# A change to a kernel

A Trainium2 kernel in raw Bass. Each change is traced through the code before it is run; then its result is given, and at the end why.

## The inputs

From the reference program:

~~~python
kernel_name = 'mk_decoder_postln_d2_seqx_r8_cc5f71'
~~~

The reference program's inputs, by name, type and shape:

~~~text
x: float32 [32, 64, 128]
ctx_1024: float32 [32, 64, 128]
mask_1x1xSxS2_bk1: bool [1, 1, 64, 64]
L0_attn_Wq: float32 [128, 128]
L0_attn_bq: float32 [128]
L0_attn_Wk: float32 [128, 128]
L0_attn_bk: float32 [128]
L0_attn_Wv: float32 [128, 128]
L0_attn_bv: float32 [128]
L0_xattn_W_Q: float32 [128, 128]
L0_xattn_W_K: float32 [128, 128]
L0_xattn_W_V: float32 [128, 128]
L0_xattn_W_O: float32 [128, 128]
L0_ffn_gate_w: float32 [64, 128]
L0_ffn_w_gate: float32 [64, 96, 128]
L0_ffn_w_up: float32 [64, 96, 128]
L0_ffn_w_down: float32 [64, 128, 96]
L1_attn_wq: float32 [128, 128]
L1_attn_bq: float32 [128]
L1_attn_wk: float32 [128, 128]
L1_attn_bk: float32 [128]
L1_attn_wv: float32 [128, 128]
L1_attn_bv: float32 [128]
L1_attn_wo: float32 [128, 128]
L1_attn_bo: float32 [128]
L1_xattn_Wq: float32 [128, 128]
L1_xattn_bq: float32 [128]
L1_xattn_Wk: float32 [128, 128]
L1_xattn_bk: float32 [128]
L1_xattn_Wv: float32 [128, 128]
L1_xattn_bv: float32 [128]
L1_xattn_Wo: float32 [128, 128]
L1_xattn_bo: float32 [128]
L1_ffn_sg: float32 [352, 128]
L1_ffn_su: float32 [352, 128]
L1_ffn_sd: float32 [128, 352]
L1_ffn_rg: float32 [7, 352, 128]
L1_ffn_ru: float32 [7, 352, 128]
L1_ffn_rd: float32 [7, 128, 352]
L1_ffn_wr: float32 [7, 128]
L1_ffn_rb: float32 [7]
~~~

## The kernel

This version passes the check below. Parts that the changes do not touch are left out, as marked.

~~~python
from contextlib import ExitStack
import numpy as np
import concourse.bass as bass
from concourse import mybir
B, T, D, H = 32, 64, 128, 16
DK = D // H
NT = B * T
P = 128
NP = NT // P
G = 4
NC = NP // G
CW = G * P
# ... lines 13 to 20 left out
R1 = 7
# ... lines 22 to 37 left out
         "iota": 16, "moe_up": 16, "moe_upb": 16, "moe_down": 16, "ffn": 2 * 16}
SLOTS = 4 * CW
NBLOCK = R1 * 4
ROW = D + 2
MORE = R1
NTILE = NC + R1 + MORE
# ... lines 44 to 49 stand in the diff
def constants():
    c = {}
    c["ident"] = np.eye(P, dtype=np.float32)
    b, t = np.arange(P) // T, np.arange(P) % T
    same = b[:, None] == b[None, :]
    ok = same & (t[:, None] <= t[None, :])
# ... lines 56 to 73 left out
    c["count_to"] = np.repeat(np.arange(MORE)[None, :], P, 0).astype(np.float32)
# ... lines 75 to 87 left out
def build(nc, d, out, upto=6):
    ctx = ExitStack()
    with ctx:
        def sb(name, shape, dt=F32):
            return ctx.enter_context(nc.sbuf_tensor(name, shape, dt))
        sems = {}
        def S(name):
            if name not in sems:
                sems[name] = ctx.enter_context(nc.semaphore(name.replace(".", "_")))
            return sems[name]
        big = [ctx.enter_context(nc.psum_tensor(f"big{i}", [P, 1024], F32)) for i in range(2)]
# ... lines 99 to 117 left out
        stats = sb("stats", [P, NP, 6])
        mv = sb("mv", [P, NP, 2])
        veps = sb("veps", [P, NP])
        rstd = sb("rstd", [P, NP])
# ... lines 122 to 125 left out
        packed = {k: sb(k, [P, sum(n for _, n in cols)]) for k, cols in PACKS.items()}
        def place(k, name):
            at = 0
            for other, n in PACKS[k]:
                if other == name:
                    return packed[k][:, at:at + n]
                at += n
# ... lines 133 to 146 left out
        negm = sb("negm", [P, NP])
# ... lines 148 to 160 left out
        def masked(*at):
            return [pv(a, HH * CW).rearrange("p (m t) -> p m t", m=HH) for a in at]
# ... lines 163 to 184 left out
        hp = [rv(8384 + i * 1024, 1024).rearrange("p (c t) -> p c t", c=2) for i in range(3)]
        h_full = [pv(8384 + i * 1024 + 512, 512) for i in range(3)]
# ... lines 187 to 190 left out
        back = [flat_v[:, i * 2 * CW:(i + 1) * 2 * CW].rearrange("p (n r h) -> p n r h", r=2, n=G) for i in range(NC)]
# ... lines 192 to 244 left out
        LB = {"x0": (None,) * 4, "lin": tuple(f"L1_attn_b{c}" for c in "qkvo"),
              "x1": tuple(f"L1_xattn_b{c}" for c in "qkvo")}
        LAG = {"x0": 2, "x1": 2, "lin": 1}
        SEQ = ["a0", "x0", "moe", "lin", "x1", "ffn"][:upto]
        LAST = SEQ[-1]
        ORD = {L: n for n, L in enumerate(i for i in SEQ if i in attn_layers)}
        XORD = {L: n for n, L in enumerate(i for i in SEQ if i in ("x0", "x1"))}
        XG = {"a0": NC, "x0": NP // 2, "moe": NC, "lin": NP // 2, "x1": NP // 2, "ffn": NC}
        LN0 = {L: sum(XG[i] for i in SEQ[:SEQ.index(L)]) for L in SEQ}
        scaled = [i for i in SEQ if XG[i] == NC or i == "x1"]
        RS0 = {L: sum(XG[i] for i in scaled[:scaled.index(L)]) for L in scaled}
# ... lines 256 to 259 left out
        def xt_wait(eng, L, ch):
            Lb = before(L)
            eng.wait_ge(S("ln.xT_ready"), LN0[Lb] + (ch + 1) * XG[Lb] // NC)
# ... lines 263 to 273 left out
        NJ = NTILE * 3
        def chunk_of(n):
            return SHARED_AT.index(n) if n in SHARED_AT else None
        def nth(n):
            return ROUTED_AT.index(n) if n in ROUTED_AT else None
# ... lines 279 to 296 left out
        slot_of = {}
        turn = {"big": 0, "one": 0}
        rotate = {"big": [0, 1], "one": [0, 1, 2, 3]}
        def take(pe, kind, job, sem, count, at=None):
            n = len(rotate[kind])
            i = rotate[kind][turn[kind] % n] if at is None else at
            turn[kind] += at is None
            if (kind, i) in reader:
                pe.wait_ge(S(reader[kind, i][0]), reader[kind, i][1])
            reader[kind, i] = (sem, count)
            slot_of[job] = (big if kind == "big" else one)[i]
            return slot_of[job]
        @block.tensor
        def _(pe):
# ... lines 311 to 313 left out
            def a0():
# ... lines 315 to 344 left out
                for ch in range(NC):
                    pe.wait_ge(S("a0.e_ready"), ch + 1)
                    o = take(pe, "one", ("a0.sum", ch), "a0.rinv", ch + 1)
                    mm(o[:, 0:G], cst["same_batch"], rsum[:, ch * G:ch * G + G], start=True, stop=True).then_inc(S("a0.sum_psum"), 1)
# ... lines 349 to 357 left out
            def xTr(L, g):
# ... lines 359 to 361 left out
                pe.wait_ge(S("ln.x_ready"), LN0[L] + g + 1)
# ... lines 363 to 365 left out
                last.then_inc(S("ln.xT_psum"), 1)
            def proj(L, c, ch, src):
                w = W[LW[L]["qk".index(c)]]
                o = take(pe, "one", (L, c, ch), f"{L}.{c}_out", ch + 1)
                mm(o[:], w, src[:, ch * CW:ch * CW + CW], start=True, stop=True).then_inc(S(f"{L}.{c}_psum"), 1)
            def vjob(L, ch, src):
                o = take(pe, "one", (L, "v", ch), "attn.v_out", NC * ORD[L] + ch + 1)
                for i in range(G):
                    for u in range(2):
                        at = batch_at(ch * G + i, u)
# ... lines 376 to 396 left out
            def attention(L):
                lin = L == "lin"
                src = xT if lin else ctxT
# ... lines 400 to 422 left out
                def scores(r):
# ... lines 424 to 432 left out
                    for half, u in tiles4:
                        at = batch_at(r, u)
# ... lines 435 to 481 left out
                for i in steps(L):
# ... lines 483 to 509 left out
                    if now:
                        pv = take(pe, "one", (L, "pv", e), "attn.o_raw", done(L, e))
# ... lines 512 to 515 left out
                    at = e if lin else i
                    if at in (2, 4):
                        queries(L, at // 2 + 1)
                    if (e + 1) % 2 == 0 and 0 <= (e + 1) // 2 < NC:
                        vjob(L, (e + 1) // 2, src)
# ... lines 521 to 528 left out
            def turn_keys(c):
                pe.wait_ge(S("moe.sel"), c + 1)
                o = take(pe, "one", ("moe.kT", c), "moe.keys", c + 1)
                for i in range(G):
                    for u in range(2):
                        r = slice(T * u, T * u + T)
# ... lines 535 to 537 left out
            def moe():
                turn_keys(NC - 1)
                pe.wait_ge(S("moe.listed"), NC)
                o = take(pe, "one", "moe.both", "moe.best", 1)
# ... lines 542 to 546 left out
                o = take(pe, "one", "moe.tok", "moe.toks", 1)
# ... lines 548 to 551 left out
                def tokens_turned(g):
                    if g == 0:
                        for half, name in enumerate(("moe.xg_first", "moe.xg0")):
                            o = take(pe, "one", ("moe.xd", 0, half), "moe.xdT", half + 1)
# ... lines 556 to 560 left out
                    o = take(pe, "one", ("moe.xd", g), "moe.xdT", g + 2)
# ... lines 562 to 565 left out
                def hidden(q):
# ... lines 567 to 570 left out
                    for g in (4 * q, 4 * q + 2):
                        pe.wait_ge(S("moe.xdT"), q + 2 if g else 1)
                        o = take(pe, "one", ("moe.h", g), "moe.h", g // 2 + 1)
# ... lines 574 to 579 left out
                def hidden_turned(g):
                    pe.wait_ge(S("moe.h"), 2 * g + 2)
                    o = take(pe, "one", ("moe.ht", g), "moe.hT", g + 1)
# ... lines 583 to 585 left out
                def lower(g):
                    if g == 0:
                        ldone("moe_down")
                    elif g == 2:
                        pe.wait_ge(S("ld_moe_down2"), 16)
                    pe.wait_ge(S("moe.hT"), g + 1)
                    o = take(pe, "one", ("moe.y", g), "moe.yf", g + 1)
# ... lines 593 to 598 left out
                def back_to_tokens(b):
# ... lines 600 to 602 left out
                    if q == 0:
                        if ch % 2 == 0:
                            take(pe, "big", ("moe.o2", ch // 2), "ln.summed", LN0["moe"] + ch + 2)
# ... lines 606 to 645 left out
            def route(c):
                pe.wait_ge(S("ffn.sofar"), c + 1)
                o = take(pe, "one", ("ffn.pos", c), "ffn.row", c + 1)
                t = slice(c * G, c * G + G)
                mm(o[:, 0:G * R1], upperb[:], selb[:, t, :].rearrange("p n e -> p (n e)"), start=True, stop=False)
                mm(o[:, 0:G * R1], onesb[:], sofar[:, t, :].rearrange("p n e -> p (n e)"), start=False, stop=True).then_inc(S("ffn.pos_psum"), 1)
            def passes(o, weights, data, start, stop):
                for i, (a_, b_) in enumerate(PASSES):
# ... lines 654 to 656 left out
            def count():
                pe.wait_ge(S("ffn.all_sofar"), 1)
                o = take(pe, "one", "ffn.count", "ffn.flag", 1)
                mm(o[:, 0:R1], onesb[:], sofar[:, NP, :], start=True, stop=True).then_inc(S("ffn.count_psum"), 1)
            def turn_in(n):
                k = nth(n)
                pe.wait_ge(S(f"ffn.xg{k % 2}"), 16 * (k // 2 + 1))
                o = take(pe, "one", ("ffn.x", n), "ffn.xs_low", n + 1, at=2)
                for i in range(G):
                    last = nc.tensor.transpose(o[:, i * P:i * P + P], xin[k % 2][:, i, 0:D], cst["ident"])
                last.then_inc(S("ffn.x_psum"), 1)
            def down(j):
                n, c = j // 3, j % 3
                k, e = CUTS[c][1], weights_of(n)
                if c == 0:
                    take(pe, "one", ("ffn.acc", n), "ffn.acc_sb", n + 1, at=n % 2)
# ... lines 673 to 679 stand in the diff
                passes(slot_of["ffn.acc", n][:], w, [hp[c][0:k, i, :] for i in range(2)], c == 0, c == 2).then_inc(S("ffn.d_psum"), 1)
            def turn_back(n):
                pe.wait_ge(S("ffn.acc_sb"), n + 1)
                o = take(pe, "one", ("ffn.yt", n), *(("ffn.shared", chunk_of(n) + 1) if n in SHARED_AT else ("ffn.y_out", nth(n) + 1)), at=3)
                for i in range(G):
                    last = nc.tensor.transpose(o[:, i * P:i * P + P], acc[:, i * P:i * P + P], cst["ident"])
                last.then_inc(S("ffn.yt_psum"), 1)
            def unit(j):
                n, c = j // 3, j % 3
                if j < NJ:
# ... lines 690 to 694 left out
                    o = take(pe, "big", ("ffn.gu", j), "ffn.gu_read", j + 1)
# ... lines 696 to 705 left out
                if c == 2 and n == NTILE - 1:
                    turn_back(n - 1)
            def ffn():
                route(NC - 1)
                for j in range(3, NJ + 2):
                    unit(j)
# ... lines 712 to 723 stand in the diff
                        last = mm(o[:, g % 2 * 512:g % 2 * 512 + 512], cst["ident"], back[g][:, :, r, :], start=False, stop=r == 1, skip_group_check=True)
                    last.then_inc(S("ffn.sum_psum"), 1)
            def context_keys(L, chunks):
                for ch in chunks:
                    proj(L, "k", ch, ctxT)
            for L in SEQ:
# ... lines 730 to 735 left out
                elif L == "moe":
                    moe()
                elif L == "ffn":
# ... lines 739 to 743 left out
        def dve_ln_a(dve, link, L, g, src, n):
            t = slice(g * n, g * n + n)
            if src is not None:
                nc.vector.tensor_tensor(s[:, t, :], src, (s if L in ("lin", "x1") else x)[:, t, :], ALU.add).then_inc(S("ln.summed"), 1)
            dve.wait_ge(S("ln.summed"), LN0[L] + g + 1)
            for i in range(n):
                last = nc.vector.bn_stats(stats[:, g * n + i, :], s[:, g * n + i, :])
            link(last)
            for i in range(n):
                last = nc.vector.bn_aggr(mv[:, g * n + i, :], stats[:, g * n + i, :])
            last.then_inc(S("ln.stats"), 1)
        def dve_ln_b(dve, L, g, n):
            dve.wait_ge(S("ln.rstd"), RS0[L] + g + 1)
            for k in range(g * n, g * n + n):
                last = nc.vector.tensor_scalar(x[:, k, :], s[:, k, :], mv[:, k, 0:1], rstd[:, k:k + 1], ALU.subtract, ALU.mult)
            last.then_inc(S("ln.x_ready"), 1)
        @block.vector
        def _(dve):
            chain = [0]
            def link(ins):
                chain[0] += 1
                ins.then_inc(S("dve_chain"), 1)
                dve.wait_ge(S("dve_chain"), chain[0])
            v = nc.vector
            def a0():
                for ch in range(NC):
                    cs = slice(ch * CW, ch * CW + CW)
                    dve.wait_ge(S("a0.k_psum"), ch + 1)
                    v.tensor_scalar(kT0[:, cs], slot_of["a0.k", ch][:], bcol["L0_attn_bk"], None, ALU.add).then_inc(S("a0.k_out"), 1)
                    dve.wait_ge(S("a0.v_psum"), ch + 1)
                    v.tensor_tensor(v0[:, cs].rearrange("p (g d) -> p g d", g=G), slot_of["a0.v", ch][:].rearrange("p (g d) -> p g d", g=G),
                                    brow["L0_attn_bv"].unsqueeze(1).to_broadcast([P, G, D]), ALU.add).then_inc(S("a0.v_out"), 1)
                for ch in range(NC):
                    cs = slice(ch * CW, ch * CW + CW)
                    dve.wait_ge(S("a0.s_psum"), ch + 1)
                    v.tensor_tensor(sm0[:, cs].rearrange("p (g d) -> p g d", g=G), slot_of["a0.s", ch][:].rearrange("p (g d) -> p g d", g=G),
                                    cst["causal_add"].unsqueeze(1).to_broadcast([P, G, P]), ALU.add).then_inc(S("a0.masked"), 1)
# ... lines 781 to 790 left out
                for ch in range(NC):
                    dve.wait_ge(S("a0.mb_psum"), ch + 1)
                    v.tensor_scalar(negm[:, ch * G:ch * G + G], slot_of["a0.mb", ch][:, 0:G], -float(D) ** -0.5, None, ALU.mult)\
                        .then_inc(S("a0.negm"), 1)
                dve.wait_ge(S("ld_x"), LOADS["x"])
                v.tensor_scalar(maskneg[:], mask8[:], NEG, None, ALU.mult).then_inc(S("maskneg"), 1)
                for ch in range(NC):
                    dve.wait_ge(S("a0.sum_psum"), ch + 1)
                    v.reciprocal(rinv[:, ch * G:ch * G + G], slot_of["a0.sum", ch][:, 0:G]).then_inc(S("a0.rinv"), 1)
                    dve.wait_ge(S("a0.o_psum"), ch + 1)
                    dve.wait_ge(S("a0.rinv"), ch + 1)
                    for i in range(G):
                        k = ch * G + i
                        last = v.scalar_tensor_tensor(out=s[:, k, :], in0=slot_of["a0.o", ch][:, i * P:i * P + P], scalar=rinv[:, k:k + 1],
                                                      in1=x[:, k, :], op0=ALU.mult, op1=ALU.add)
                    last.then_inc(S("ln.summed"), 1)
# ... lines 807 to 815 left out
            def features(ch):
                for c, dst in (("k", kl[ch % 2]), ("q", qs[:, ch % 2])):
                    dve.wait_ge(S(f"lin.{c}_out"), ch + 1)
                    v.scalar_tensor_tensor(out=dst, in0=dst, scalar=1.0, in1=rl["kq".index(c)], op0=ALU.min, op1=ALU.add)\
                        .then_inc(S(f"lin.{c}_features"), 1)
            def start_stage(L, ch):
                if L == "lin" and ch < 2:
                    features(ch)
                elif L == "moe":
# ... lines 825 to 827 left out
                elif L == "ffn":
                    choose_two(ch)
            def attention(L):
# ... lines 831 to 854 left out
                def values_in(c):
# ... lines 856 to 858 left out
                    for u in range(2):
                        r = slice(T * u, T * u + T)
                        dst = vbd[r, c % 2, :, :, u * VC:u * VC + DK]
                        src = slot_of[L, "v", c][r].rearrange("p (g h d) -> p g h d", g=G, h=H)
                        if LB[L][2] is None:
                            last = v.tensor_copy(dst, src)
                        else:
                            bias = brow[LB[L][2]][r, :].rearrange("p (h d) -> p h d", h=H).unsqueeze(1).to_broadcast([T, G, H, DK])
                            last = v.tensor_tensor(dst, src, bias, ALU.add)
# ... lines 868 to 918 left out
            def choose_experts(g):
# ... lines 920 to 931 left out
                v.tensor_tensor(ex0[:, t, :], lg[:, t, :], m8[:, t, 0:1].to_broadcast([P, G, E0]), ALU.subtract).then_inc(S("moe.less"), 1)
# ... lines 933 to 956 left out
            def choose_two(g):
# ... lines 958 to 963 left out
                v.tensor_tensor(lg1[:, :, 0:R1], slot_of["ffn", "lg", g][:, 0:G * 8].rearrange("p (g e) -> p g e", g=G)[:, :, 0:R1],
                                rbrow.unsqueeze(1).to_broadcast([P, G, R1]), ALU.add).then_inc(S("ffn.lg"), 1)
# ... lines 966 to 969 left out
                v.tensor_tensor(wn1[:, t, 0:R1], lg1[:, :, 0:R1], m81[:, :, 0:1].to_broadcast([P, G, R1]), ALU.subtract).then_inc(S("ffn.gap"), 1)
# ... lines 971 to 985 left out
            def slots(g):
                t = slice(g * G, g * G + G)
                dve.wait_ge(S("ffn.pos_psum"), g + 1)
                v.tensor_tensor(row1, slot_of["ffn.pos", g][:, 0:G * R1].rearrange("p (n e) -> p n e", e=R1),
                                cst["expert_at"].unsqueeze(1).to_broadcast([P, G, R1]), ALU.add).then_inc(S("ffn.row"), 1)
# ... lines 991 to 995 left out
                v.scalar_tensor_tensor(out=slot[:, 0, t], in0=rowsum, scalar=1.0, in1=rowmax, op0=ALU.subtract, op1=ALU.subtract)
# ... lines 997 to 999 left out
                link(v.tensor_reduce(wsum[:, t], wtwo, X, ALU.add))
# ... lines 1001 to 1003 left out
                link(v.tensor_tensor(wtwo, wtwo, wone, ALU.subtract))
                if g >= 1:
                    dve.wait_ge(S("ffn.scattered"), 16 * 2 * G * g)
                v.tensor_reduce(stage[:, :, 1, D], wone, X, ALU.add)
                v.tensor_reduce(stage[:, :, 0, D], wtwo, X, ALU.add)
                v.tensor_copy(stage[:, :, :, D + 1], cst["dest"].rearrange("p (n r) -> p n r", r=2)[:, t, :]).then_inc(S("ffn.slots"), 1)
            def share_out():
# ... lines 1011 to 1015 left out
                link(v.tensor_tensor_scan(upto_, flags, zcol[0:1].to_broadcast([1, R1 * 3]), 0.0, ALU.add, ALU.add))
                link(v.tensor_tensor(rank, upto_, flags, ALU.subtract))
                def over_all(ap):
                    return ap.unsqueeze(1).to_broadcast([1, MORE, R1 * 3])
                link(v.tensor_tensor(hit, over_all(rank), cst["count_to"][0:1].unsqueeze(2).to_broadcast([1, MORE, R1 * 3]), ALU.is_equal))
                link(v.tensor_tensor(hit, hit, over_all(flags), ALU.mult))
                for i, (name, base) in enumerate((("more_expert", 0.0), ("more_block", float(NBLOCK)))):
                    m = slice(i * MORE, i * MORE + MORE)
                    tmp = (other, hit)[i]
                    link(v.tensor_tensor(tmp, hit, over_all(cst[name][0:1]), ALU.mult))
                    link(v.tensor_reduce(found[:, m], tmp, X, ALU.add))
                    last = v.tensor_scalar(more[:, m], found[:, m], base, None, ALU.add)
                last.then_inc(S("ffn.more"), 1)
            def moe():
# ... lines 1030 to 1034 left out
                v.tensor_scalar(toks, slot_of["moe.tok"][:, 0:16], -1.0, float(NT), ALU.mult, ALU.add).then_inc(S("moe.toks"), 1)
# ... lines 1036 to 1046 left out
                def tokens_in(g):
# ... lines 1048 to 1054 left out
                    t = slice(4 * g, 4 * g + 4)
                    for n in range(4 * g, 4 * g + 4):
                        last = v.tensor_tensor(wsl4[:, n, :], xg[:, n, D + 4 * n:D + 4 * n + 4], cst["own_expert"], ALU.mult)
                    link(v.tensor_reduce(wsum[:, t], xg[:, t, D:D + E0], X, ALU.add))
                    v.tensor_reduce(wsl[:, t], wsl4[:, t, :], X, ALU.add)
# ... lines 1060 to 1066 left out
                def in_three(g):
# ... lines 1068 to 1070 left out
                    t = slice(4 * g, 4 * g + 4)
                    link(v.tensor_copy(yp[:, t, 0, :], y3))
                    link(v.tensor_tensor(r3, y3, yp[:, t, 0, :], ALU.subtract))
                    link(v.tensor_copy(yp[:, t, 1, :], r3))
                    v.tensor_tensor(yp[:, t, 2, :], r3, yp[:, t, 1, :], ALU.subtract).then_inc(S("moe.yp"), 1)
# ... lines 1076 to 1100 left out
            def split_low(k, parts=("gu", "dn")):
# ... lines 1102 to 1104 left out
                if "gu" in parts:
                    dve.wait_ge(S("ffn.w_high"), 2 * k + 1)
                    v.tensor_tensor(gur, gu, whigh[e][:, 0:2 * I1].bitcast(F32), ALU.subtract).then_inc(S("ffn.w_split"), 1)
                if "dn" in parts:
                    dve.wait_ge(S("ffn.w_high"), 2 * k + 2)
                    v.tensor_tensor(dnr, dn, whigh[e][:, 2 * I1:].bitcast(F32), ALU.subtract).then_inc(S("ffn.dn_split"), 1)
            def x_low(n):
                dve.wait_ge(S("ffn.xs_high"), n + 1)
                if n in SHARED_AT:
                    g = chunk_of(n)
                    dve.wait_ge(S("ln.xT_ready"), LN0["x1"] + 2 * g + 2)
                    v.tensor_tensor(xs[n % 2][:, 1, :], xT[:, g * CW:g * CW + CW], xs[n % 2][:, 0, :].bitcast(F32), ALU.subtract)\
                        .then_inc(S("ffn.xs_low"), 1)
                    return
                v.tensor_tensor(xs[n % 2][:, 1, :], slot_of["ffn.x", n][:], xs[n % 2][:, 0, :].bitcast(F32), ALU.subtract)\
                    .then_inc(S("ffn.xs_low"), 1)
            def slots_taken(n):
                k = nth(n)
# ... lines 1123 to 1126 left out
                else:
                    link(v.tensor_scalar(rowmax, to, 2 * NT - 0.5, float(CW), ALU.is_gt, ALU.mult))
                    v.tensor_tensor(dest[:, k, :], to, rowmax, ALU.add).then_inc(S("ffn.taken"), 1)
            def shared_in(n):
                g = chunk_of(n)
                dve.wait_ge(S("ffn.yt_psum"), n + 1)
                t = slice(g * G, g * G + G)
                v.tensor_tensor(s[:, t, :], slot_of["ffn.yt", n][:].rearrange("p (n d) -> p n d", n=G), x[:, t, :], ALU.add)\
                    .then_inc(S("ffn.shared"), 1)
            def unit(j):
# ... lines 1137 to 1141 left out
                v.tensor_tensor(h_full[c][0:k], sil[j % 2][0:k, :], slot_of["ffn.gu", j][0:k, 512:1024], ALU.mult).then_inc(S("ffn.gu_read"), 1)
                dve.wait_ge(S("ffn.gu_read"), j + 1)
                v.tensor_copy(hp[c][0:k, 0, :], h_full[c][0:k]).then_inc(S("ffn.h_high"), 1)
                if not low_by_pool(n, c):
                    dve.wait_ge(S("ffn.h_high"), j + 1)
                    v.tensor_tensor(hp[c][0:k, 1, :], h_full[c][0:k], hp[c][0:k, 0, :].bitcast(F32), ALU.subtract).then_inc(S("ffn.h_low"), 1)
# ... lines 1148 to 1162 left out
                if c == 1 and n - 2 in SHARED_AT:
                    shared_in(n - 2)
            def ffn():
                slots(NC - 1)
                for j in range(2, NJ):
                    unit(j)
# ... lines 1169 to 1189 stand in the diff
            link(v.memset(vbd[:].rearrange("p a g h c -> p (a g h c)"), 0.0))
            v.memset(vbd[0:64, :, :, :, DK:DK + 1].rearrange("p a g h c -> p (a g h) c"), 1.0)
            v.memset(vbd[64:128, :, :, :, VC + DK:VC + DK + 1].rearrange("p a g h c -> p (a g h) c"), 1.0).then_inc(S("set_up"), 1)
            dve.wait_ge(S("ld_first"), LOADS["first"])
            v.tensor_copy(identb[:], cst["ident"])
            v.tensor_copy(first_row[:], cst["first_row"])
# ... lines 1196 to 1200 left out
        def _(act):
            chain = [0]
            def link(ins):
                chain[0] += 1
                ins.then_inc(S("act_chain"), 1)
                act.wait_ge(S("act_chain"), chain[0])
            a = nc.scalar.activation
            def xT_out(L, g):
                if L == LAST:
                    return
                n = NP // XG[L]
                act.wait_ge(S("ln.xT_psum"), LN0[L] + g + 1)
                a(xT[:, g * n * P:(g + 1) * n * P], slot_of[L, "xT", g][:, 0:n * P], ACT.Copy).then_inc(S("ln.xT_ready"), 1)
            def a0():
                for ch in range(NC):
                    act.wait_ge(S("a0.q_psum"), ch + 1)
                    a(qT0[:, ch * CW:ch * CW + CW], slot_of["a0.q", ch][:], ACT.Identity, bias=bcol["L0_attn_bq"]).then_inc(S("a0.q_out"), 1)
# ... lines 1218 to 1220 left out
                for ch in range(NC):
                    act.wait_ge(S("a0.negm"), ch + 1)
                    for i in range(G):
                        k = ch * G + i
                        last = a(sm0[:, k * P:k * P + P], sm0[:, k * P:k * P + P], ACT.Exp, bias=negm[:, k:k + 1], scale=float(D) ** -0.5,
# ... lines 1226 to 1230 left out
            def keys_out(L, ch):
                act.wait_ge(S(f"{L}.k_psum"), ch + 1)
                dst, src = kT[:, ch * CW:ch * CW + CW], slot_of[L, "k", ch][:]
                if LB[L][1] is None:
                    a(dst, src, ACT.Copy).then_inc(S(f"{L}.k_out"), 1)
                else:
                    a(dst, src, ACT.Identity, bias=bcol[LB[L][1]]).then_inc(S(f"{L}.k_out"), 1)
            def queries_out(L, ch):
# ... lines 1239 to 1242 left out
                dst, src = qs[:, i, :], slot_of[L, "q", ch][:]
                if LB[L][0] is None:
                    a(dst, src, ACT.Copy).then_inc(S(f"{L}.q_out"), 1)
                else:
                    a(dst, src, ACT.Identity, bias=bcol[LB[L][0]]).then_inc(S(f"{L}.q_out"), 1)
            def features_out(ch):
                for n, (c, dst) in enumerate((("k", kl[ch % 2]), ("q", qs[:, ch % 2]))):
# ... lines 1250 to 1254 left out
                    b, src = bcol[LB["lin"][1 - n]], slot_of["lin", c, ch][:]
                    a(dst, src, ACT.Exp, bias=b)
                    a(rl[n], src, ACT.Relu, bias=b).then_inc(S(f"lin.{c}_out"), 1)
            def queries_masked(L, ch, part):
                if part == 0:
# ... lines 1260 to 1265 left out
                    elif L == "x0":
                        act.wait_ge(S("a0.s_psum" if ch == 0 else "a0.o_psum"), NC)
                    elif L == "x1":
                        act.wait_ge(S("attn.e_psum"), pairs_done("lin", G * (ch + 3) - 1))
                for m in range(4 * part, 4 * part + 4):
                    last = a(qx[L][ch % 2][:, m, :], qs[:, ch % 2, :], ACT.Copy, scale=cst["head_of"][:, m:m + 1])
                if part == 1:
                    last.then_inc(S("attn.qx"), 1)
            def start_stage(L, ch):
# ... lines 1275 to 1278 left out
                elif L in attn_layers and ch < 2:
                    queries_out(L, ch)
            def exp_logits(ch):
                t = slice(ch * G, ch * G + G)
# ... lines 1283 to 1291 left out
            def attention(L):
                lin = L == "lin"
                lag = LAG[L]
                def probs(p):
# ... lines 1296 to 1298 left out
                    a(PT[:, p % 2].rearrange("p h t -> p (h t)"), slot_of[L, "e", p][:], ACT.Exp, scale=float(DK) ** -0.5)\
                        .then_inc(S("attn.p_ready"), 1)
                for i in steps(L):
# ... lines 1302 to 1327 left out
                    if now:
# ... lines 1329 to 1331 left out
                        dst, src = oraw[:, e % 2].rearrange("p g t -> p (g t)"), slot_of[L, "pv", e][:]
                        if lin:
                            a(dst, src, ACT.Identity, bias=cst["den_eps"]).then_inc(S("attn.o_raw"), 1)
                        else:
                            a(dst, src, ACT.Copy).then_inc(S("attn.o_raw"), 1)
                    at = e if lin else i
                    if at in (2, 4):
                        if lin:
                            features_out(at // 2 + 1)
                        else:
                            queries_out(L, at // 2 + 1)
# ... lines 1343 to 1345 left out
                    elif i < NQ:
# ... lines 1347 to 1349 left out
                    if L == "x0" and "moe" in SEQ:
# ... lines 1351 to 1353 left out
                        elif e == 8:
                            exp_logits(1)
                        elif e == 9:
# ... lines 1357 to 1365 left out
            def moe():
                exp_logits(NC - 1)
                keys_in(NC - 1)
                for q in range(4):
# ... lines 1370 to 1379 left out
                    for i in range(4):
                        n = 4 * q + i
                        last = a(yf[:, i * P:i * P + P], slot_of["moe.y", q][:, i * P:i * P + P], ACT.Copy, scale=wsl[:, n:n + 1])
# ... lines 1383 to 1393 left out
            def split_high(k, parts=("gu", "dn")):
                if k < E1:
# ... lines 1396 to 1398 left out
                    elif k == 1:
# ... lines 1400 to 1410 left out
            def x_high(n):
# ... lines 1412 to 1415 left out
                if n in SHARED_AT:
                    g = chunk_of(n)
                    act.wait_ge(S("ln.xT_ready"), LN0["x1"] + 2 * g + 2)
                    src = xT[:, g * CW:g * CW + CW]
                else:
                    act.wait_ge(S("ffn.x_psum"), nth(n) + 1)
                    src = slot_of["ffn.x", n][:]
                a(xs[n % 2][:, 0, :], src, ACT.Copy).then_inc(S("ffn.xs_high"), 1)
            def gaps(g):
                act.wait_ge(S("ffn.gap"), g + 1)
                t = slice(g * G, g * G + G)
                a(wn1[:, t, 0:R1], wn1[:, t, 0:R1], ACT.Exp).then_inc(S("ffn.exp"), 1)
                act.wait_ge(S("ln.x_ready"), LN0["x1"] + 2 * g + 2)
# ... lines 1429 to 1438 left out
            def y_out(n):
                k = nth(n)
# ... lines 1441 to 1444 left out
                for i in range(G):
                    last = a(yb[k % 2][:, i, :], slot_of["ffn.yt", n][:, i * P:i * P + P], ACT.Copy, scale=wslot[:, k, i:i + 1])
                last.then_inc(S("ffn.y_out"), 1)
            def unit(j):
# ... lines 1449 to 1451 left out
                if j >= 2:
                    act.wait_ge(S("ffn.gu_read"), j - 1)
# ... lines 1454 to 1466 left out
                    acc_out(n - 1)
            def ffn():
                gaps(NC - 1)
                for j in range(2, NJ):
                    unit(j)
                acc_out(NTILE - 1)
# ... lines 1473 to 1484 stand in the diff
                    if "x0" in SEQ:
                        for ch in (0, 1):
                            keys_out("x0", ch)
                    act.wait_ge(S("ld_first"), LOADS["first"])
                    a0()
                elif L == "moe":
                    moe()
                elif L == "ffn":
# ... lines 1493 to 1496 left out
        def _(pl):
            chain = [0]
            def link(ins):
                chain[0] += 1
                ins.then_inc(S("pool_chain"), 1)
                pl.wait_ge(S("pool_chain"), chain[0])
            g_ = nc.gpsimd
# ... lines 1504 to 1509 stand in the diff
                    g_.tensor_tensor(rstd[:, t], veps[:, t], mhalf[:, t], ALU.pow).then_inc(S("ln.rstd"), 1)
                    return
                link(g_.tensor_tensor(rstd[:, t], veps[:, t], mhalf[:, t], ALU.pow))
                for k in range(g * n, g * n + n):
                    last = g_.tensor_scalar(x[:, k, :], s[:, k, :], mv[:, k, 0:1], rstd[:, k:k + 1], ALU.subtract, ALU.mult)
                last.then_inc(S("ln.x_ready"), 1)
            def keys_masked(L, ch, part):
                if part == 0:
                    pl.wait_ge(S(f"{L}.k_out"), ch + 1)
                    if ch >= 2:
                        pl.wait_ge(S("x.m_psum"), NP * XORD[L] + G * (ch - 1))
                    elif L == "x1" and ch == 1:
                        pl.wait_ge(S("attn.e_psum"), pairs_done("lin", NP - 1))
                for m in range(4 * part, 4 * part + 4):
                    last = g_.tensor_scalar(kx[L][ch % 2][:, m, :], kT[:, ch * CW:ch * CW + CW], cst["head_of"][:, m:m + 1], 1.0, ALU.mult, ALU.mult)
                if part == 1:
                    last.then_inc(S("x.kx"), 1)
            def attention(L):
                lin = L == "lin"
                for i in steps(L):
# ... lines 1530 to 1532 left out
                    if L != "x0" and 0 <= e < NQ:
                        t = slice(2 * e, 2 * e + 2)
                        Lb = before(L)
                        pl.wait_ge(S("ln.x_ready"), LN0[Lb] + XG[Lb] * e // NQ + 1)
                        bo = brow[LB[L][3]].unsqueeze(1).to_broadcast([P, 2, D])
                        g_.tensor_tensor(s[:, t, :], x[:, t, :], bo, ALU.add).then_inc(S("attn.pre"), 1)
                    if 0 <= e - 2 < NQ:
                        ln(L, e - 2)
# ... lines 1541 to 1549 left out
            def scatter(c, part):
                pl.wait_ge(S("prefill"), 16)
                pl.wait_ge(S("ffn.slots"), c + 1)
                pl.wait_ge(S("ffn.staged"), c + 1)
                for i in part:
                    n = c * G + i
                    for r in range(2):
                        g_.indirect_dma_start(out=xd, out_offset=bass.IndirectOffsetOnAxis(ap=slot[:, r, n:n + 1], axis=0),
                                              in_=stage[:, i, r, :], in_offset=None).then_inc(S("ffn.scattered"), 16)
            def ffn():
                scatter(NC - 1, range(G))
                def scatter_back(k):
                    pl.wait_ge(S("ffn.y_out"), k + 1)
                    for i in range(G):
                        g_.indirect_dma_start(out=y2, out_offset=bass.IndirectOffsetOnAxis(ap=dest[:, k, i:i + 1], axis=0),
# ... lines 1565 to 1577 stand in the diff
            g_.tensor_copy(empty.rearrange("p (i c) -> p i c", c=ROW)[:, :, D + 1], cst["dump"]).then_inc(S("empty"), 1)
            pl.wait_ge(S("set_up"), 1)
            for L in SEQ:
                if L == "a0" and "x0" in SEQ:
                    pl.wait_ge(S("ld_first"), LOADS["first"])
                    for ch in range(2):
                        for part in range(2):
                            keys_masked("x0", ch, part)
                if L == "moe":
                    pl.wait_ge(S("moe.toks"), 2)
                    pl.wait_ge(S("moe.rows"), ROWS_WRITTEN)
                    for n in range(16):
                        g_.indirect_dma_start(out=xg[:, n, :], out_offset=None, in_=xw,
                                              in_offset=bass.IndirectOffsetOnAxis(ap=toki[:, n:n + 1], axis=0)).then_inc(S(f"moe.xg{n // 4}" if n >= 2 else "moe.xg_first"), 16)
                    pl.wait_ge(S("moe.h_psum"), 8)
                    link(g_.memset(vbd[:].rearrange("p a g h c -> p (a g h c)"), 0.0))
                    link(g_.memset(vbd[0:64, :, :, :, DK:DK + 1].rearrange("p a g h c -> p (a g h) c"), 1.0))
                    g_.memset(vbd[64:128, :, :, :, VC + DK:VC + DK + 1].rearrange("p a g h c -> p (a g h) c"), 1.0).then_inc(S("vbd_again"), 1)
                    pl.wait_ge(S("vbd_again"), 1)
# ... lines 1597 to 1602 left out
                for g in range(XG[L]):
                    ln(L, g)
        @block.sync
        def _(sp):
            def load(name, dst, src):
                sp.dma_start(dst, src).then_inc(S("ld_" + name), 16)
# ... lines 1609 to 1617 left out
            load("first", packed["rows"][:], d["rows"].rearrange("(a n) -> a n", a=1).to_broadcast([P, sum(n for _, n in PACKS["rows"])]))
# ... lines 1619 to 1644 left out
            def moe():
                rows = xw.rearrange("(b n t) c -> b t n c", b=2, t=T)
                def write_rows(c0, c1):
                    sp.wait_ge(S("ln.x_ready"), LN0["x0"] + 2 * c1)
# ... lines 1649 to 1663 left out
            def ffn():
                def x_in(k, at):
# ... lines 1666 to 1668 left out
                    sp.dma_start(xin[k % 2].rearrange("p i c -> p (i c)"), at).then_inc(S(f"ffn.xg{k % 2}"), 16)
# ... lines 1670 to 1680 left out
                experts = [sp.value_load(more[0:1, k:k + 1], min_val=0, max_val=R1) for k in range(MORE)]
                blocks = [sp.value_load(more[0:1, MORE + k:MORE + k + 1], min_val=0, max_val=NBLOCK) for k in range(MORE)]
# ... lines 1683 to 1685 left out
                    x_in(e, xd_blocks[:, 4 * e, :])
                x_in(R1, xd_blocks[:, bass.ds(blocks[0], 1), :])
                for k in range(1, MORE):
                    x_in(R1 + k, xd_blocks[:, bass.ds(blocks[k], 1), :])
                    if k + 1 < MORE:
                        weights_in(k + 1, bass.ds(experts[k + 1], 1))
# ... lines 1692 to 1698 stand in the diff
                    moe()
                if L in attn_layers:
                    attention(L)
                if L == "ffn":
                    ffn()
# ... lines 1704 to 1709 stand in the diff
    return np.ascontiguousarray(a.reshape(2, NP, T, D).transpose(0, 2, 1, 3).reshape(P, NP * D))
def turned(a):
    return np.ascontiguousarray(a.reshape(2, NP, T, D).transpose(3, 1, 0, 2).reshape(D, NT))
def lay_out(inputs):
    a = {k: np.asarray(v) for k, v in inputs.items()}
    m = {"x": tiles(a["x"]), "xT": turned(a["x"]), "ctxT": turned(a["ctx_1024"])}
    for L in ("L1_attn_wo", "L1_xattn_Wo"):
# ... lines 1717 to 1749 left out
~~~

## The check

Each version is built for the chip and then run in the instruction-level simulator with its race detector on. The run must end, and the outputs must be finite and agree with the reference within bounds. A version can fail by a data race, a semaphore race, a deadlock, NaN or inf, wrong values, a read of memory that it has not written, or a refusal by the build. The simulator fills memory that was never written with NaN and refuses most reads of bytes that still belong to an earlier tile.

## Change 1, to the kernel above

~~~diff
--- before.py
+++ after.py
@@ -44,6 +44,7 @@
 SHARED_AT = (0, 1, 2, NTILE - 1)
 ROUTED_AT = [n for n in range(NTILE) if n not in SHARED_AT]
 ROWS_WRITTEN = 6 * 16
+LAST_CHUNKS = (3, 0, 2, 1)
 def token_order():
     p, b2, t = np.meshgrid(np.arange(NP), np.arange(2), np.arange(T), indexing="ij")
     return (b2 * NP * T + p * T + t).reshape(-1)
@@ -673,7 +674,7 @@
                 if c == 0:
                     pe.wait_ge(S("ffn.dn_split"), splits_for(n))
                 if low_by_pool(n, c):
-                    pe.wait_ge(S("ffn.h_pool"), nth(n) + 1)
+                    pe.wait_ge(S("ffn.by_pool"), nth(n) + 1)
                 else:
                     pe.wait_ge(S("ffn.h_low"), low_count(n, c))
                 w = [whigh[e][0:k, 2 * I1 + c * D:2 * I1 + (c + 1) * D], wlowr[e][1][0:k, c * D:(c + 1) * D]]
@@ -712,12 +713,12 @@
                     if j == 4:
                         count()
                 turn_back(NTILE - 1)
-                pe.wait_ge(S("ffn.shared"), NC)
-                for g in range(NC):
-                    o = take(pe, "big", ("ffn.sum", g), "ffn.gu_read", NJ, at=g // 2)
+                pe.wait_ge(S("ffn.shared"), 2)
+                for g in range(2):
+                    o = take(pe, "big", ("ffn.sum", g), "ffn.gu_read", NJ, at=g)
                     mm(o[:, g % 2 * 512:g % 2 * 512 + 512], cst["ident"], s[:, g * G:g * G + G, :].rearrange("p n d -> p (n d)"),
                        start=True, stop=False, skip_group_check=True)
-                for g in range(NC):
+                for g in range(2):
                     pe.wait_ge(S(f"ffn.back{g}"), 16)
                     o = slot_of["ffn.sum", g]
                     for r in range(2):
@@ -1169,21 +1170,31 @@
                 for n in (NTILE - 2, NTILE - 1):
                     if n in SHARED_AT:
                         shared_in(n)
-                def minus_mean(g):
-                    dve.wait_ge(S("ln.rstd"), RS0["ffn"] + g + 1)
+                def minus_mean(at):
+                    dve.wait_ge(S("ln.rstd"), RS0["ffn"] + at + 1)
+                    g = LAST_CHUNKS[at]
                     t = slice(g * G, g * G + G)
                     v.scalar_tensor_tensor(out=negm[:, t], in0=mv[:, t, 0], scalar=-1.0, in1=rstd[:, t], op0=ALU.mult, op1=ALU.mult)\
                         .then_inc(S("ffn.negm"), 1)
-                for g in range(NC):
-                    dve.wait_ge(S("ffn.sum_psum"), g + 1)
+                dve.wait_ge(S("ffn.shared"), NC)
+                dve.wait_ge(S("ffn.back3"), 16)
+                t = slice(3 * G, 4 * G)
+                for r in range(2):
+                    link(v.tensor_tensor(s[:, t, :], s[:, t, :], back[3][:, :, r, :], ALU.add))
+                for at, g in enumerate(LAST_CHUNKS):
+                    if g < 2:
+                        dve.wait_ge(S("ffn.sum_psum"), g + 1)
+                    elif g == 2:
+                        dve.wait_ge(S("ffn.by_pool"), R1 + MORE + 2)
                     for i in range(G):
-                        last = v.bn_stats(stats[:, g * G + i, :], slot_of["ffn.sum", g][:, g % 2 * 512 + i * P:g % 2 * 512 + i * P + P])
+                        src = slot_of["ffn.sum", g][:, g % 2 * 512 + i * P:g % 2 * 512 + i * P + P] if g < 2 else s[:, g * G + i, :]
+                        last = v.bn_stats(stats[:, g * G + i, :], src)
                     link(last)
                     for i in range(G):
                         last = v.bn_aggr(mv[:, g * G + i, :], stats[:, g * G + i, :])
                     last.then_inc(S("ln.stats"), 1)
-                    if g >= 1:
-                        minus_mean(g - 1)
+                    if at >= 1:
+                        minus_mean(at - 1)
                 minus_mean(NC - 1)
             v.memset(mhalf[:], -0.5)
             v.memset(zcol[:], 0.0)
@@ -1473,12 +1484,12 @@
                 for n in (NTILE - 2, NTILE - 1):
                     if n in ROUTED_AT:
                         y_out(n)
-                for g in range(NC):
-                    act.wait_ge(S("ffn.negm"), g + 1)
+                for at, g in enumerate(LAST_CHUNKS):
+                    act.wait_ge(S("ffn.negm"), at + 1)
                     for i in range(G):
                         k = g * G + i
-                        last = a(x[:, k, :], slot_of["ffn.sum", g][:, g % 2 * 512 + i * P:g % 2 * 512 + i * P + P], ACT.Identity,
-                                 bias=negm[:, k:k + 1], scale=rstd[:, k:k + 1])
+                        src = slot_of["ffn.sum", g][:, g % 2 * 512 + i * P:g % 2 * 512 + i * P + P] if g < 2 else s[:, k, :]
+                        last = a(x[:, k, :], src, ACT.Identity, bias=negm[:, k:k + 1], scale=rstd[:, k:k + 1])
                     last.then_inc(S("ln.x_ready"), 1)
             for L in SEQ:
                 if L == "a0":
@@ -1504,6 +1515,8 @@
             def ln(L, g):
                 n = NP // XG[L]
                 t = slice(g * n, g * n + n)
+                if L == "ffn":
+                    t = slice(LAST_CHUNKS[g] * n, LAST_CHUNKS[g] * n + n)
                 pl.wait_ge(S("ln.stats"), LN0[L] + g + 1)
                 link(g_.tensor_scalar(veps[:, t], mv[:, t, 1], LN_EPS, None, ALU.add))
                 if L in RS0:
@@ -1565,13 +1578,20 @@
                                               in_=yb[k % 2][:, i, :], in_offset=None).then_inc(S(f"ffn.y_scattered{k % 2}"), 16)
                 for k, n in enumerate(ROUTED_AT):
                     pl.wait_ge(S("ffn.h_high"), 3 * n + 1)
-                    g_.tensor_tensor(hp[0][:, 1, :], h_full[0], hp[0][:, 0, :].bitcast(F32), ALU.subtract).then_inc(S("ffn.h_pool"), 1)
+                    g_.tensor_tensor(hp[0][:, 1, :], h_full[0], hp[0][:, 0, :].bitcast(F32), ALU.subtract).then_inc(S("ffn.by_pool"), 1)
                     if k >= 2:
                         scatter_back(k - 2)
                 scatter_back(R1 + MORE - 2)
                 scatter_back(R1 + MORE - 1)
-                for g in range(NC):
-                    ln("ffn", g)
+                t = slice(2 * G, 3 * G)
+                pl.wait_ge(S("ffn.shared"), NC - 1)
+                pl.wait_ge(S("ffn.back2"), 16)
+                for r in range(2):
+                    g_.tensor_tensor(s[:, t, :], s[:, t, :], back[2][:, :, r, :], ALU.add).then_inc(S("ffn.by_pool"), 1)
+                    pl.wait_ge(S("ffn.by_pool"), R1 + MORE + r + 1)
+                    ln("ffn", r)
+                for at in range(2, NC):
+                    ln("ffn", at)
             link(g_.memset(empty, 0.0))
             g_.memset(mrow[:], 0.0).then_inc(S("mrow_zero"), 1)
             pl.wait_ge(S("ld_first"), LOADS["first"])
@@ -1692,7 +1712,7 @@
                 for k in range(2):
                     sp.wait_ge(S(f"ffn.y_scattered{k}"), 16 * G * (R1 + MORE) // 2)
                 rows = y2[0:2 * NT].rearrange("(p n r) h -> p (n r h)", n=NP, r=2)
-                for g in range(NC):
+                for g in LAST_CHUNKS:
                     sp.dma_start(flat_v[:, g * 2 * CW:(g + 1) * 2 * CW], rows[:, g * 2 * CW:(g + 1) * 2 * CW]).then_inc(S(f"ffn.back{g}"), 16)
             for L in SEQ:
                 if L == "moe":
@@ -1704,6 +1724,8 @@
             n = NP // XG[LAST]
             for g in range(XG[LAST]):
                 sp.wait_ge(S("ln.x_ready"), LN0[LAST] + g + 1)
+                if LAST == "ffn":
+                    g = LAST_CHUNKS[g]
                 sp.dma_start(out[:, g * n * D:(g + 1) * n * D], x[:, g * n:(g + 1) * n, :].rearrange("p n d -> p (n d)")).then_inc(S("stored"), 16)
             sp.wait_ge(S("stored"), 16 * XG[LAST])
 def tiles(a):
~~~

### Trace

1. Hunks in order.
 - `LAST_CHUNKS = (3, 0, 2, 1)` is a new module constant.
 - PE `down`: the wait is renamed from `ffn.h_pool` to `ffn.by_pool`.
 - PE tail: waits `ffn.shared` at 2, and sums only g = 0, 1, with `at=g` and column half `g % 2`.
 - DVE tail: `minus_mean(at)`, two linked adds into s chunk 3, statistics in the new order from PSUM or s.
 - ACT tail: new order, source PSUM or s.
 - Pool `ln`: t is remapped for ffn.
 - Pool ffn: increments renamed, two adds into s chunk 2, `ln` calls interleaved.
 - SP: back loads and output stores follow LAST_CHUNKS.

2. Constants. NP = 2048/128 = 16, G = 4, NC = 4, R1 = MORE = 7, NTILE = 18, NJ = 54. SHARED_AT is (0, 1, 2, 17), so ROUTED_AT has 14 entries, equal to R1 + MORE. Pool's loop brings `ffn.by_pool` to 14, and the two adds bring it to 15 and 16. Pool waits for `R1 + MORE + r + 1`, which is 15 and then 16; DVE waits for `R1 + MORE + 2` = 16. Only Pool increments it.

3. Can the rename strand a waiter? PE waits `nth(n) + 1`, from 1 to 14, and the Pool loop supplies it in the same order. The extra two increments come after the last scatter, where no PE wait needs a 15. Whether an unprinted line, such as those at the head of DVE `unit`, still names `ffn.h_pool` cannot be read; the printed waits are all renamed.

4. PE tail. `ffn.shared` is raised by DVE `shared_in` for n = 0, 1, 2, 17, that is chunks 0, 1, 2, 3. The value 2 therefore means chunks 0 and 1 of s are written, exactly those PE streams. g = 0 takes big[0][:, 0:512], and g = 1 takes big[1][:, 512:1024]. These are separate tensors and separate banks. `take` waits on the recorded last reader of each big tensor, an `ffn.gu_read` count of at most 54, which DVE reaches without PE's tail. Each bank gets start=True once, then two start=False products. The PSUM page says the first clears the bits of its own bank only, so neither group disturbs the other.

5. Is s stable while PE reads it? The DVE adds touch `slice(3 * G, 4 * G)` and the Pool adds `slice(2 * G, 3 * G)`. PE reads chunks 0 and 1. The ranges are disjoint.

6. DVE adds on chunk 3. `dve.wait_ge(S("ffn.shared"), NC)` covers the earlier DVE write of s chunk 3, and `ffn.back3` at 16 covers the DMA. The first add is linked before the second reads its result, and the second is linked before bn_stats. The DVE page warns that a same-engine read after write needs a semaphore; link supplies it each time. Shapes: back[3][:, :, r, :] is [128, 4, 128], because 2*CW = 1024 = 4*2*128, which matches s[:, 12:16, :]. Both inputs start at partition 0, so the quadrant hang does not arise.

7. Pool adds on chunk 2. `ffn.shared` at 3 means `shared_in` of n = 2 has completed, which is chunk 2. `ffn.back2` at 16 covers the load. The r = 0 add is followed by the wait for 15 before the r = 1 add rereads s. All operands are in SBUF, so GpSimd may execute it, and each core stays in its own partitions.

8. Deadlock question: Pool puts `ln("ffn", 0)` between its adds while DVE waits for both adds.
 - DVE at=0, g=3 needs only shared and back3, and raises `ln.stats` to LN0+1.
 - Pool passes ln 0 on chunk 3 and raises `ln.rstd` to RS0+1, then adds r = 1, reaching 16, and then waits in ln 1 for LN0+2.
 - DVE at=1, g=0 needs `ffn.sum_psum` 1 from PE, which needs back0. It raises LN0+2 before `minus_mean(0)`.
 - DVE at=2, g=2 needs 16, already issued ahead of Pool's ln 1 wait. It raises LN0+3, then `minus_mean(1)` takes RS0+2 from ln 1.
 - DVE at=3, g=1 needs `ffn.sum_psum` 2, raises LN0+4, then `minus_mean(2)`; the final `minus_mean(3)` takes RS0+4.

 No cycle appears. SP's loads need only the scatters, which precede Pool's new waits.

9. Do the indices agree? Pool `ln` uses chunk LAST_CHUNKS[g] for call g, and DVE raises stats in that same order. `minus_mean(at)` waits for RS0+at+1 and reads the same chunk's mv and rstd. mv goes DVE bn_aggr, `ln.stats`, Pool, `ln.rstd`, DVE, so that same-engine read is closed through Pool. The `t` inside `ln` and inside `minus_mean` is local and does not change the outer slice.

10. ACT. For at = 0 the source is s chunk 3: `ffn.negm` 1 follows DVE's linked adds. For at = 2 the source is s chunk 2: Pool's 16 was waited by DVE before its statistics, and `ffn.negm` 3 comes later still. For at = 1 and 3 the source is PSUM after `ffn.sum_psum`. The write to x chunk g could meet `shared_in`, which reads x; the DVE wait for `ffn.shared` at NC completes all four before any negm increment.

11. PSUM collisions. DVE reads big[0] bank 0 in at=1 while PE may write big[1]'s second bank. ACT reads big[0] after negm 2, when DVE can only be reading big[1]. ACT reads big[1] after negm 4, issued after `ln.rstd` RS0+4, hence after the last statistics. No bank is shared at one time.

12. SP. Stores wait `ln.x_ready` LN0+g+1 with the loop's g, and only then remap it, matching ACT's increment order. All four chunks are stored once, and the final count 16*4 is unchanged. The loads all follow the same scatter waits as before, and each has its own semaphore. What flat_v overlays is left out, but the written bytes and the preceding waits are the same; the new readers come only after those loads, and no printed line rewrites the bytes afterwards.

13. Weighing. No fault follows from the printed lines. The riskiest new access is DVE and ACT reading s chunk 2, written by Pool. It is closed by `dve.wait_ge(S("ffn.by_pool"), R1 + MORE + 2)`, with ACT behind `ffn.negm`. The remaining doubt is an unprinted use of the old semaphore name. The forecast is a pass.

Verdict before the run: it passes the check (chance of passing: 90 in 100).

### Result

The version passed the check. It also gave the right result on a Trainium2 chip.

## Why change 1 passed

A near version failed with a data race:

~~~text
RaceCondition: Single-core race (core 0)
READ(s) without proper synchronization with prior op WRITE(s) which is DVE instruction #1026, but this READ is only synchronized with DVE instructions through #1025.
Prior Instruction I-6302 : DVE TensorTensor wait:S[ffn_yt_psum]>=18 out=[dt.float32@s_set+1536:[[2048, 128], [1, 512]]] in=[dt.float32@one3_set:[[512, 128], [1, 512]], dt.float32@x_set+1536:[[2048, 128], [1, 512]]] op=AluOpType.add  update:S[ffn_shared]++1
[cut]
~~~

From that version to this one:

~~~diff
--- before.py
+++ after.py
@@ -1177,4 +1177,5 @@
                     v.scalar_tensor_tensor(out=negm[:, t], in0=mv[:, t, 0], scalar=-1.0, in1=rstd[:, t], op0=ALU.mult, op1=ALU.mult)\
                         .then_inc(S("ffn.negm"), 1)
+                dve.wait_ge(S("ffn.shared"), NC)
                 dve.wait_ge(S("ffn.back3"), 16)
                 t = slice(3 * G, 4 * G)
~~~

The tightest place is the DVE queue itself. `shared_in` for n = 17 writes s chunk 3 and increments `ffn.shared`; the next printed DVE work on that chunk is `link(v.tensor_tensor(s[:, t, :], s[:, t, :], back[3][:, :, r, :], ALU.add))`, which reads it. Both run on DVE, and the DVE page says that its pipeline drain does not make a same-engine read after write safe; a semaphore is needed. `dve.wait_ge(S("ffn.shared"), NC)` supplies it: `shared_in` runs four times, so 4 is met only when the last one has completed.

The near version lacks exactly that line. Its message names the DVE write I-6302, waiting for `ffn_yt_psum` 18 and updating `ffn_shared`, with output at s_set+1536, which is 12 × 128, the start of chunk 3. The read is synchronized only through DVE instruction #1025, one short of #1026. The reader is cut off from the message; it is likely the first of the two added adds. `dve.wait_ge(S("ffn.back3"), 16)` did not help, since the back loads wait for the scatters, not for `ffn.shared`.

In the kernel before the change, PE was the next reader of s and waited for `ffn.shared` at NC.

The trace in hindsight. The forecast was right. Step 6 decided it: it names the `ffn.shared` wait as cover for the earlier DVE write of chunk 3, and the near run confirms that need. Steps 2, 7 and 8 recount correctly: 14, 15, 16 for `ffn.by_pool`, and no cycle of waits.

Step 13 ranks the wrong access as riskiest, "DVE and ACT reading s chunk 2, written by Pool"; the near failure is in chunk 3, DVE after DVE, which step 6 had already closed.

Step 3 left open whether unprinted lines still use `ffn.h_pool`; the pass shows no such wait blocks the run. Step 12 rested on left-out lines for what `flat_v` overlays; the simulator found no race there, and the chip run gave right values.

To carry over. When a sum moves from another engine onto the engine that wrote its input, check that a wait covering that write, or an explicit drain, still stands there before the read; queue order on DVE does not cover the read.
